# A change to a kernel

A Trainium2 kernel in raw Bass. Each change is traced through the code before it is run; then its result is given, and at the end why.

## The inputs

From the reference program:

~~~python
kernel_name = 'mk_gnn_resnorm_d4_gnn_r32_69cb88'
~~~

The reference program's inputs, by name, type and shape:

~~~text
x: float32 [3125, 128]
src: int32 [103125]
dst: int32 [103125]
edge_weight: float32 [103125]
L0_gnn_weight: float32 [128, 128]
L0_gnn_b: float32 [128]
L1_gnn_W: float32 [128, 128]
L1_gnn_att_src: float32 [4, 32]
L1_gnn_att_dst: float32 [4, 32]
L1_gnn_gat_bias: float32 [128]
L1_gnn_skip_W: float32 [128, 128]
L1_gnn_skip_b: float32 [128]
L1_gnn_ln_g: float32 [128]
L1_gnn_ln_b: float32 [128]
L2_gnn_Wq: float32 [128, 128]
L2_gnn_Wk: float32 [128, 128]
L2_gnn_Wv: float32 [128, 128]
L2_gnn_Wo: float32 [128, 128]
L3_gnn_w1_l: float32 [128, 256]
L3_gnn_w1_r: float32 [128, 256]
L3_gnn_b1: float32 [256]
L3_gnn_w2_l: float32 [256, 128]
L3_gnn_w2_r: float32 [256, 128]
L3_gnn_b2: float32 [128]
~~~

## The kernel

This version passes the check below. Parts that the changes do not touch are left out, as marked.

~~~python
from contextlib import ExitStack
import concourse.bass as bass
from concourse import mybir
F32 = mybir.dt.float32
BF16 = mybir.dt.bfloat16
I32 = mybir.dt.int32
I16 = mybir.dt.int16
ALU = mybir.AluOpType
ACT = mybir.ActivationFunctionType
AX_X = mybir.AxisListType.X
P = 128
N = 3125
D = 128
E = 103125
NT = -(-N // P)
NP = NT * P
REST = N - (NT - 1) * P
BANK = 512
CW = 400
NCW = NP // CW
# ... lines 21 to 23 left out
HEADS = 4
PAIR = 64
C = D // HEADS
# ... lines 27 to 48 left out
EXACT = 256
EPS_LN = 1e-5
# ... lines 51 to 59 left out
        self.L0_gnn_weight = ins["L0_gnn_weight"]
        self.L0_gnn_b = ins["L0_gnn_b"]
        self.L1_gnn_W = ins["L1_gnn_W"]
        self.L1_gnn_att_src = ins["L1_gnn_att_src"]
        self.L1_gnn_att_dst = ins["L1_gnn_att_dst"]
        self.L1_gnn_gat_bias = ins["L1_gnn_gat_bias"]
        self.L1_gnn_skip_W = ins["L1_gnn_skip_W"]
        self.L1_gnn_skip_b = ins["L1_gnn_skip_b"]
        self.L1_gnn_ln_g = ins["L1_gnn_ln_g"]
        self.L1_gnn_ln_b = ins["L1_gnn_ln_b"]
        self.L2_gnn_Wq = ins["L2_gnn_Wq"]
        self.L2_gnn_Wk = ins["L2_gnn_Wk"]
        self.L2_gnn_Wv = ins["L2_gnn_Wv"]
        self.L2_gnn_Wo = ins["L2_gnn_Wo"]
# ... lines 74 to 79 left out
class NormBuffers:
    def __init__(self, sb, layer):
        self.s6 = sb(f"{layer}_ln_s6", [P, NT, 6])
        self.mean = sb(f"{layer}_ln_mean", [P, NT])
        self.dif = sb(f"{layer}_ln_dif", [P, NT])
        self.var = sb(f"{layer}_ln_var", [P, NT])
        self.root = sb(f"{layer}_ln_root", [P, NT])
def edge_tables(nc, k):
    with ExitStack() as ctx:
        def sb(name, shape, dt=F32):
            return ctx.enter_context(nc.sbuf_tensor(name, shape, dt))
        def sem(name):
            return ctx.enter_context(nc.semaphore(name))
# ... lines 93 to 96 left out
        pair = sb("pair", [P, ECT, P, 2])
# ... lines 98 to 118 left out
        own = sb("own", [P, WT, 2 * P])
# ... lines 120 to 126 left out
        end = sb("end", [P, WT])
        crowd = sb("crowd", [P, WT])
        first = sb("first", [P, WT])
        more = sb("more", [P, WT])
        past = sb("past", [P, WT])
        before = sb("before", [P, WT])
        nought = sb("nought", [P, 2 * (NP - ROWS) * NP // P])
        ps = ctx.enter_context(nc.psum_tensor("ps_tab", [P, 8, BANK], F32))
# ... lines 135 to 142 left out
        block = ctx.enter_context(nc.Block())
# ... lines 144 to 220 left out
            def step(ins):
                count[0] += 1
                ins.then_inc(dve_done, 1)
                dve.wait_ge(dve_done, count[0])
# ... lines 225 to 368 left out
        def sb(name, shape, dt=F32):
            return ctx.enter_context(nc.sbuf_tensor(name, shape, dt))
        def sem(name):
            return ctx.enter_context(nc.semaphore(name))
# ... lines 373 to 376 left out
        ps = ctx.enter_context(nc.psum_tensor("bm_ps", [P, 8, BANK], F32))
        used, lows, made, copied, redo_step, redo_made, redo_used, redo_copied, redo_stored = map(
            sem, ("bm_used", "bm_lows", "bm_made", "bm_copied", "bm_redo_step", "bm_redo_made", "bm_redo_used",
                  "bm_redo_copied", "bm_redo_stored"))
        stored = [[sem(f"bm_stored{s}{h}") for h in range(2)] for s in range(2)]
        block = ctx.enter_context(nc.Block())
        WHY = "the tables' ranges lie inside the columns"
        BANKS = 4
        PER_BANK = LW // BANKS
        HALF_BANKS = BANKS // 2
        HALF_LW = LW // 2
        WIDE = 2 * SL
# ... lines 389 to 518 left out
def tile_columns(t, width=D, per_bank=4):
    return t // per_bank, (t % per_bank) * width
def flat(ps, columns=NP):
    return ps[:, :, :].rearrange("p b c -> p (b c)")[:, 0:columns]
def tiles_of(ps):
    return flat(ps).rearrange("p (t d) -> p t d", d=D)
def project(pe, ps, left, weights):
    for t in range(NT):
        b, c = tile_columns(t)
        for n, (lt, w) in enumerate(zip(left, weights)):
            last = pe.matmul(ps[:, b, c:c + D], lt[:, t * P:(t + 1) * P], w, start=n == 0, stop=True,
                             skip_group_check=n > 0)
    return last
def turn(pe, ps, nodes, ident):
    for t in range(NT):
        b, c = tile_columns(t)
        last = pe.transpose(ps[:, b, c:c + P], nodes[:, t, :], ident)
    return last
# ... lines 537 to 539 left out
        last = pe.transpose(ps[:, b, c:c + P], feats[:, t * P:(t + 1) * P], ident)
# ... lines 541 to 544 left out
class Chain:
    def __init__(self, eng, sem):
        self.eng, self.sem, self.n = eng, sem, 0
    def step(self, ins):
        self.n += 1
        ins.then_inc(self.sem, 1)
        self.eng.wait_ge(self.sem, self.n)
def normalise(dve, ch, b, src, dst, var_ready, root_ready, n):
    for t in range(NT):
        last = dve.bn_stats(b.s6[:, t, :], src[:, t, :])
# ... lines 555 to 571 left out
def normalise_rest(act, b, src, dst, var_ready, root_ready, n):
    act.wait_ge(var_ready, 2 * n - 1)
    act.activation(b.root[:], b.var[:], ACT.Sqrt).then_inc(root_ready, 1)
    act.wait_ge(var_ready, 2 * n)
    for t in range(SPLIT, NT):
        last = act.activation(dst[:, t], src[:, t], ACT.Identity, scale=b.root[:, t:t + 1], bias=b.mean[:, t:t + 1])
    last.then_inc(root_ready, 1)
# ... lines 579 to 581 left out
    rows = matrix.rearrange("(t p) c -> t p c", p=P)
# ... lines 583 to 593 left out
        def sem(what):
            return ctx.enter_context(nc.semaphore(f"{name}_{what}"))
# ... lines 596 to 599 left out
        ps = ctx.enter_context(nc.psum_tensor(f"{name}_ps", [P, 8, BANK], F32))
        loaded = [sem(f"loaded{u}") for u in range(UN)]
# ... lines 602 to 605 left out
        block = ctx.enter_context(nc.Block())
# ... lines 607 to 613 left out
        def _(sp):
            load_tiles(sp, k.count_sr, ring, used, loaded)
            if load_inv:
                sp.dma_start(inv_deg[:], k.inv_deg_d.partition_broadcast(P)).then_inc(inv_in, 16)
# ... lines 618 to 674 left out
def gcn_gat_rows(nc, k, heads, cols, e, count):
    with ExitStack() as ctx:
        def sb(name, shape, dt=F32):
            return ctx.enter_context(nc.sbuf_tensor(name, shape, dt))
        def sem(name):
            return ctx.enter_context(nc.semaphore(name))
        TWO = 2
        WIDE = TWO * P
        SUPERS = -(-NT // TWO)
        LAST = SUPERS - 1
        RINGS = 6
        BLOCKS = 2
        PIECES = -(-NT // BLOCKS)
        CUT = RINGS * BLOCKS
        ROWS = PAIR + C + 1
        FLOOR = -1.0e29
        WIDTH = D + 3 * HEADS
        GROUPS = ((0, 12), (12, 20), (20, 25))
        PLACES = (((0, 0, 3), (1, 3, 3), (2, 6, 3), (7, 9, 3)), ((0, 12, 3), (1, 15, 3), (2, 18, 2)),
                  ((4, 20, 3), (5, 23, 2)))
        PER_BANK = BANK // P
# ... lines 696 to 698 left out
        src_rows = sb("gr_src_rows", [P, HEADS, NP])
        count_t = sb("gr_count_t", [P, NT, WIDE])
# ... lines 701 to 703 left out
        XT = e_flat[:, 0:NP]
        HT = e_flat[:, NP:2 * NP]
        agg = r[:, 0, :]
        T = r[:, 1, :].rearrange("p (t d) -> p t d", d=D)
        left = e_flat[:, 0:UN * D].rearrange("p (u d) -> p u d", d=D)
        att = e_flat[:, UN * D:(UN + 2) * D].rearrange("p (s h c) -> p s h c", s=2, c=C)
        mixed = e_flat[:, (UN + 2) * D:(UN + 4) * D].rearrange("p (s h c) -> p s h c", s=2, c=C)
        ring = [src_rows[:, u, :] for u in range(HEADS)] + [
            count_t[:].rearrange("p t c -> p (t c)")[:, 0:NP]]
        gcn_w = sb("gr_gcn_w", [D, D])
        gcn_bias = sb("gr_gcn_bias", [D, 1])
        mixing = sb("gr_mixing", [D, WIDTH])
        watt = sb("gr_watt", [P, 2 * HEADS])
        eps = sb("gr_eps", [P, 1])
        norm = NormBuffers(sb, "gcn")
# ... lines 719 to 722 left out
        lift_u = sb("gr_lift_u", [P, HEADS, TWO])
        out_t = sb("gr_out_t", [P, P])
        node = sb("gr_node", [P, TWO, TWO * (C + 1)])
        ps = ctx.enter_context(nc.psum_tensor("gr_ps", [P, 8, BANK], F32))
# ... lines 727 to 733 left out
        loaded = [sem(f"gr_loaded{j}") for j in range(TWO)]
# ... lines 735 to 741 left out
        nodes_in, next_in = sem("gr_nodes_in"), sem("gr_next_in")
        block = ctx.enter_context(nc.Block())
        counts_out = k.count_sr.rearrange("(b p) c -> p b c", p=P)
        both = k.ident[0:ROWS, :].rearrange("p (q c) -> p q c", c=PAIR)[:, :, 0:C + 1]
        def need(eng, what, value):
            if not isinstance(value, int) or value > 0:
                eng.wait_ge(what, value)
        def is_super(g, which):
# ... lines 750 to 755 stand in the diff
            work(0)
            with eng.Fori(1, LAST - 1) as g:
                work(g)
            work(LAST - 1)
            work(LAST)
# ... lines 761 to 767 left out
        def _(sp):
# ... lines 769 to 775 left out
            def super_tile(g):
# ... lines 777 to 789 left out
                w = width(g) * P
                sp.dma_start(counts_out[:, :, bass.ds(g * WIDE, w)], count_t[:, :, 0:w]).then_inc(stored, 16)
# ... lines 792 to 812 stand in the diff
            sp.wait_ge(stored, SUPERS * 16)
# ... lines 814 to 824 left out
            def super_tile(g):
                for j in range(width(g)):
                    pool.wait_ge(loaded[j], g * 16 + 16)
                    own = count[:, j, bass.ds((g * TWO + j) * P, P)]
                    pool.tensor_tensor(own, own, k.ident[:], ALU.add).then_inc(looped, 1)
# ... lines 830 to 838 left out
        def _(pe):
# ... lines 840 to 860 left out
            def turn_x(n):
                pe.wait_ge(x_ready, n + 1)
                for t in range(*GROUPS[n]):
                    b, c = tile_columns(t)
                    last = pe.transpose(ps[:, b, c:c + P], k.X[:, t, :], k.ident[:])
                last.then_inc(x_turned, 1)
# ... lines 867 to 873 left out
            def turn_piece(g, h, i):
                u = g * HEADS + h
                if i == 0:
                    pe.wait_ge(ranged, u + 1)
                    need(pe, raised, u * PIECES)
                    if h == 0:
                        pe.wait_ge(taken_n, g * 5 + width(g))
                    if h == 1:
# ... lines 882 to 891 stand in the diff
                for j in range(width(g)):
# ... lines 893 to 905 left out
            def other_counts(g):
                pe.wait_ge(raised, g * (HEADS * PIECES) + PIECES)
                turn_counts(g, 1)
            def last_counts(g):
                pe.wait_ge(taken_n, g * 5 + (width(g) + 1))
# ... lines 911 to 917 stand in the diff
                u = g * HEADS + h
                pe.wait_ge(weighed, u * 2 + 1)
                need(pe, drained, u)
# ... lines 921 to 1007 left out
        def _(act):
            def mask(g, j):
                act.wait_ge(looped, g * TWO + (j + 1))
                need(act, bests, g * (2 * HEADS) - (1 - j))
# ... lines 1012 to 1021 stand in the diff
                    need(act, stored, g * 16)
                    need(act, weighed, g * (2 * HEADS) - 1)
# ... lines 1024 to 1072 left out
            def deviate(n):
                tiles = slice(*GROUPS[n])
                act.wait_ge(var_ready, n + 1)
                act.activation(norm.root[:, tiles], norm.var[:, tiles], ACT.Sqrt, scale=1.0 / D, bias=eps[:]
                               ).then_inc(root_ready, 1)
# ... lines 1078 to 1081 left out
            def take_heads(n):
                act.wait_ge(headed, n + 1)
                for b, first, tiles in PLACES[n]:
                    own = slice(first, first + tiles)
                    mixed = ps[:, b, 0:tiles * WIDTH].rearrange("p (s w) -> p s w", w=WIDTH)
                    act.activation(heads[:, :, own, 0:C].rearrange("p h s c -> p s h c"),
# ... lines 1088 to 1093 stand in the diff
                           ).then_inc(spread, 1)
            act.activation(out_t[:, 0:1], eps[:], ACT.Sqrt)
# ... lines 1096 to 1098 left out
            for b in range(NCW):
                act.wait_ge(layered, b + 1)
                act.activation(HT[:, b * CW:(b + 1) * CW], ps[:, b, 0:CW], ACT.Relu, bias=gcn_bias[:]).then_inc(rectified, 1)
            deviate(0)
            mask(0, 0)
# ... lines 1104 to 1115 stand in the diff
                for half in range(2):
                    keep_rows(h, half)
            act.activation(out_t[:, 0:1], eps[:], ACT.Exp)
            act.wait_ge(opened, 1)
            act.wait_ge(heads_out, len(GROUPS))
# ... lines 1121 to 1125 left out
        def _(dve):
# ... lines 1127 to 1168 left out
            def level(g, pair):
# ... lines 1170 to 1178 left out
                dve.wait_ge(bests, g * (2 * HEADS) + (TWO * w * pair + TWO * w))
                dve.tensor_tensor(top, best_u[:, :, 0:w], a_d8, ALU.add).then_inc(small, 1)
                dve.wait_ge(small, done + 1)
                dve.scalar_tensor_tensor(top, top, 0.2, top, ALU.mult, ALU.max).then_inc(small, 1)
                dve.wait_ge(small, done + 2)
# ... lines 1184 to 1213 stand in the diff
                    if h:
                        weigh_rest(g, h - 1)
# ... lines 1216 to 1251 left out
            best(0, 0, 0)
            best(0, 0, 1)
# ... lines 1254 to 1267 stand in the diff
        def sem(name):
            return ctx.enter_context(nc.semaphore(name))
        RING = 4
        PIECES = ((4, 0, 4), (5, 4, 4), (6, 8, 4), (4, 12, 4), (5, 16, 4), (6, 20, 4), (4, 24, 1))
        NPIECE = len(PIECES)
        FREE_AT = (0, 0, 0, 1, 2, 3, 4)
# ... lines 1274 to 1295 stand in the diff
        x_b = pair[:, 0].rearrange("p (t d) -> p t d", d=D)
        node = pair[:, 1, 0:HEADS * FULL_NODES].rearrange("p (h t c) -> p h t c", h=HEADS, c=C + 1)
        ps = ctx.enter_context(nc.psum_tensor("ar_ps", [P, 8, BANK], F32))
        loaded = [sem(f"ar_loaded{u}") for u in range(RING)]
        (big_set, left_ready, masked, scored, bounds, bounded, raised, weighed, turned, taken, summed, kept,
         held) = map(sem, ("ar_big_set", "ar_left_ready", "ar_masked", "ar_scored", "ar_bounds", "ar_bounded",
                           "ar_raised", "ar_weighed", "ar_turned", "ar_taken", "ar_summed", "ar_kept", "ar_held"))
        (w_turned, w_out, joined, joint_out, old_turned, old_out, projected, chain, nodes_used, x_b_used, var_ready,
         root_ready, mean_ready, centred, x_ready, x_turned, xt_out, query_made, query_out) = map(
# ... lines 1305 to 1310 stand in the diff
                for u in range(RING):
                    step(lap * RING + u, u, lap)
# ... lines 1313 to 1317 left out
        def _(sp):
# ... lines 1319 to 1329 left out
                    sp.wait_ge(weighed, t * 2 + (2 * RING + 2))
                    load(t + RING, u)
# ... lines 1332 to 1341 stand in the diff
            for t in range(RING):
                pool.wait_ge(query_out, min(NCW, -(-(t + 1) * P // CW)))
                copy(t, t, 0)
            pool.wait_ge(query_out, NCW)
            each_tile_of(pool, copy, 1)
        @block.tensor
        def _(pe):
# ... lines 1349 to 1361 left out
            def turn_x(n):
                pe.wait_ge(x_ready, n + 1)
                for t in range(*GROUPS[n]):
                    b, c = tile_columns(t)
                    last = pe.transpose(ps[:, b, c:c + P], k.X[:, t, :], k.ident[:])
                last.then_inc(x_turned, 1)
# ... lines 1368 to 1375 stand in the diff
                for b in range(HB):
                    cols = slice(s * HALF + b * CW, s * HALF + (b + 1) * CW)
                    last = pe.matmul(ps[:, b, 0:CW], left[:, u % RING, :], k.XT[:, cols], start=True, stop=True)
                last.then_inc(scored, 1)
            def turn_piece(t, u, i):
# ... lines 1381 to 1387 left out
                last.then_inc(turned, 1)
            def gather(t, i):
                bank, first, n = PIECES[i]
                pe.wait_ge(taken, t * NPIECE + (NPIECE + i + 1))
# ... lines 1392 to 1398 stand in the diff
            def step(t, u, lap):
                for i in range(3):
# ... lines 1401 to 1407 left out
                if exists(t, 2):
                    score(t + 2, u + 2, 0)
# ... lines 1410 to 1422 stand in the diff
            turn_x(0)
# ... lines 1424 to 1437 stand in the diff
            def mask(t, u, lap):
                act.wait_ge(loaded[u], lap * 16 + 16)
                if not isinstance(t, int) or t > 1:
                    act.wait_ge(bounds, t * 2 + 1)
                act.activation(closed[:, u % 2], counts[u], ACT.Relu, scale=-BIG, bias=big[:]).then_inc(masked, 1)
# ... lines 1443 to 1451 left out
            def step(t, u, lap):
                for i in range(3):
                    take(t, i)
                if exists(t, 2):
                    mask(t + 2, (u + 2) % RING, lap + (u + 2) // RING)
                if exists(t, 1):
# ... lines 1458 to 1471 stand in the diff
                for t in range(*GROUPS[n]):
                    last = act.activation(dst[:, t], T[:, t], ACT.Identity, scale=norm.root[:, t:t + 1],
                                          bias=norm.mean[:, t:t + 1])
                last.then_inc(ready, 1)
            def take_queries(n):
# ... lines 1477 to 1490 stand in the diff
                normalise_tiles(0, n, T, centred)
# ... lines 1492 to 1508 stand in the diff
            dve.sem_inc(weighed, 2 * RING)
            dve.sem_inc(kept, 1)
            steps = Chain(dve, chain)
# ... lines 1512 to 1527 left out
            def measure_norm(n):
                first, end = GROUPS[n]
                own = slice(first, end)
# ... lines 1531 to 1536 stand in the diff
                steps.step(dve.scalar_tensor_tensor(norm.dif[:, own], norm.dif[:, own], D / 4.0, norm.dif[:, own], ALU.mult,
                                                    ALU.mult))
                dve.tensor_tensor(norm.var[:, own], norm.var[:, own], norm.dif[:, own], ALU.add).then_inc(var_ready, 1)
# ... lines 1540 to 1574 left out
            def weigh(t, u, s):
                dve.wait_ge(raised, t * 2 + (s + 1))
                half = slice(s * HALF, (s + 1) * HALF)
                dve.tensor_tensor_reduce(out=p[:, u % 2, half], in0=p[:, u % 2, half], in1=counts[u % RING][:, half],
                                         scale=1.0, scalar=0.0, op0=ALU.mult, op1=ALU.add,
# ... lines 1580 to 1588 stand in the diff
                if exists(t, 1):
                    lowest(t + 1, u + 1, 1)
# ... lines 1591 to 1615 left out
            finish_norm(1)
            measure_norm(2)
# ... lines 1618 to 1703 stand in the diff
            return ctx.enter_context(nc.sbuf_tensor(name, shape, dt))
        def sem(name):
            return ctx.enter_context(nc.semaphore(name))
# ... lines 1707 to 1713 left out
        ps = ctx.enter_context(nc.psum_tensor("sh_ps", [P, 8, BANK], F32))
        loaded, made, hid, y_made, y_out, own_made = map(
            sem, ("sh_loaded", "sh_made", "sh_hid", "sh_y_made", "sh_y_out", "sh_own_made"))
        block = ctx.enter_context(nc.Block())
# ... lines 1718 to 1747 left out
        def _(dve):
            dve.wait_ge(y_made, 1)
            dve.tensor_copy(Y[:], tiles_of(ps)).then_inc(y_out, 1)
# ... lines 1751 to 1759 left out
def finish_sage(nc, k, agg, own_t):
    with ExitStack() as ctx:
        def sb(name, shape, dt=F32):
            return ctx.enter_context(nc.sbuf_tensor(name, shape, dt))
        def sem(name):
            return ctx.enter_context(nc.semaphore(name))
        T = sb("fs_t", [P, NT, D])
        b = NormBuffers(sb, "sage")
        ps = ctx.enter_context(nc.psum_tensor("fs_ps", [P, 8, BANK], F32))
        chain, z_ready, gated, turned, var_ready, root_ready, x_ready, stored = map(
            sem, ("fs_chain", "fs_z", "fs_gated", "fs_turned", "fs_var", "fs_root", "fs_x", "fs_stored"))
        block = ctx.enter_context(nc.Block())
# ... lines 1772 to 1780 left out
        def _(act):
            act.wait_ge(z_ready, 1)
            act.activation(agg[:], agg[:], ACT.Sigmoid).then_inc(gated, 1)
            normalise_rest(act, b, T, T, var_ready, root_ready, 1)
        @block.tensor
        def _(pe):
            pe.wait_ge(gated, 1)
            turn_back(pe, ps, agg, k.ident[:]).then_inc(turned, 1)
        @block.sync
        def _(sp):
            sp.wait_ge(x_ready, 1)
            sp.dma_start(k.out[0:(NT - 1) * P, :].rearrange("(t p) d -> p t d", p=P), T[:, 0:NT - 1, :]
                         ).then_inc(stored, 16)
            sp.dma_start(k.out[(NT - 1) * P:N, :], T[0:REST, NT - 1, :]).then_inc(stored, 16)
            sp.wait_ge(stored, 32)
# ... lines 1796 to 1800 left out
        def _(pool):
            pool.sem_clear(range(min(free), max(free) + 1))
def program(nc, ins, out):
    k = Kernel(ins, out)
    def dram(name, shape, dt=F32):
        return nc.dram_tensor(name, shape, dt, kind="Internal").ap()
# ... lines 1807 to 1815 left out
    k.inv_deg_d = dram("inv_deg_d", (NP,))
    with ExitStack() as ctx:
        def sb(name, shape, dt=F32):
            return ctx.enter_context(nc.sbuf_tensor(name, shape, dt))
        k.X = sb("X", [P, NT, D])
        k.ident = sb("ident", [P, P])
        k.zeros = sb("zeros", [P, CW], BF16)
        with ExitStack() as edges:
            def esb(name, shape, dt=F32):
                return edges.enter_context(nc.sbuf_tensor(name, shape, dt))
# ... lines 1826 to 1838 left out
        deg = sb("deg", [P, NT])
# ... lines 1840 to 1846 stand in the diff
              nc.sbuf_tensor("att_cols", [P, 3 * HEADS, NT], F32) as cols,
              nc.sbuf_tensor("exponentials", [P, NT, 2 * P], F32) as e):
# ... lines 1849 to 1857 stand in the diff
            mean_over_edges(nc, k, "sage1", k.X, agg, inv_deg, load_inv=True)
# ... lines 1859 to 1880 left out
~~~

## The check

Each version is built for the chip and then run in the instruction-level simulator with its race detector on. The run must end, and the outputs must be finite and agree with the reference within bounds. A version can fail by a data race, a semaphore race, a deadlock, NaN or inf, wrong values, a read of memory that it has not written, or a refusal by the build. The simulator fills memory that was never written with NaN and refuses most reads of bytes that still belong to an earlier tile.

## Change 1, to the kernel above

~~~diff
--- before.py
+++ after.py
@@ -750,6 +750,13 @@
             return isinstance(g, int) and g == which
         def width(g):
             return 1 if is_super(g, LAST) else TWO
+        def slot(g, h):
+            return h % TWO if is_super(g, LAST) else 0
+        def places(g, h):
+            first = slot(g, h) * P
+            return slice(first, first + (REST if is_super(g, LAST) else WIDE))
+        def rows(g):
+            return REST if is_super(g, LAST) else P
         def columns(g):
             return NP if is_super(g, LAST) else N
         def each_super(eng, work):
@@ -792,21 +799,10 @@
                 if not is_super(g, LAST):
                     for h in range(HEADS - 1):
                         store_node(g, h)
-            sp.dma_start(gcn_w[:], k.L0_gnn_weight).then_inc(weights_in, 16)
-            sp.dma_start(gcn_bias[:], k.L0_gnn_b.rearrange("(p a) -> p a", a=1)).then_inc(weights_in, 16)
-            sp.dma_start(mixing[:, 0:D], k.L1_gnn_W).then_inc(weights_in, 16)
-            for s, a in ((0, k.L1_gnn_att_src), (1, k.L1_gnn_att_dst)):
-                sp.dma_start(att[:, s].rearrange("p h c -> p (h c)"), a.rearrange("h c -> (h c)").partition_broadcast(P)
-                             ).then_inc(weights_in, 16)
             with sp.Fori(0, NT // UN) as lap:
                 for u in range(UN):
                     sp.wait_ge(gcn_used, lap * UN + (u + 1))
                     load_rows(sp, ring[u], k.weight_rs, lap * UN + u).then_inc(gcn_in[u], 16)
-            sp.dma_start(k.skip_w[:], k.L1_gnn_skip_W).then_inc(next_in, 16)
-            for n, v in enumerate((k.L1_gnn_gat_bias, k.L1_gnn_skip_b, k.L1_gnn_ln_g, k.L1_gnn_ln_b)):
-                sp.dma_start(k.vecs[:, n], v.partition_broadcast(P)).then_inc(next_in, 16)
-            for n, v in enumerate((k.L2_gnn_Wq, k.L2_gnn_Wk)):
-                sp.dma_start(k.wqk[:, n], v).then_inc(next_in, 16)
             load(0, 0)
             load(0, 1)
             each_super(sp, super_tile)
@@ -882,10 +878,12 @@
                         pe.wait_ge(taken_n, counts_done(g))
                 if i >= RINGS:
                     pe.wait_ge(raised, u * PIECES + (i - RINGS + 1))
+                n = rows(g)
                 for s in range(i * BLOCKS, min(NT, (i + 1) * BLOCKS)):
                     for j in range(width(g)):
                         c = s % BLOCKS * WIDE + j * P
-                        last = pe.transpose(ps[:, i % RINGS, c:c + P], r[:, j, s * P:(s + 1) * P], k.ident[:])
+                        last = pe.transpose(ps[:, i % RINGS, c:c + n], r[0:n, slot(g, h) + j, s * P:(s + 1) * P],
+                                            k.ident[0:n, 0:n])
                 last.then_inc(turned, 1)
             def turn_counts(g, part):
                 first, blocks = ((0, CUT), (CUT, CUT), (2 * CUT, 1))[part]
@@ -911,7 +909,8 @@
                 turn_counts(g, 2)
             def gather(g, h, s):
                 for j in range(width(g)):
-                    last = pe.matmul(ps[j * PAIR:j * PAIR + C + 1, 7, 0:P], heads[:, h, s, :], e[:, s, j * P:(j + 1) * P],
+                    c = (slot(g, h) + j) * P
+                    last = pe.matmul(ps[j * PAIR:j * PAIR + C + 1, 7, 0:rows(g)], heads[:, h, s, :], e[:, s, c:c + rows(g)],
                                      start=s == 0, stop=s == NT - 1, skip_group_check=True)
                 return last
             def gather_first(g, h):
@@ -1012,10 +1011,10 @@
                 act.activation(closed[:, j], count[:, j], ACT.Relu, scale=-BIG, bias=big[:]).then_inc(masked, 1)
             def power(g, h, i):
                 act.wait_ge(turned, (g * HEADS + h) * PIECES + (i + 1))
-                w = width(g) * P
+                w = width(g) * rows(g)
                 for s in range(i * BLOCKS, min(NT, (i + 1) * BLOCKS)):
                     c = s % BLOCKS * WIDE
-                    last = act.activation(e[:, s, 0:w], ps[:, i % RINGS, c:c + w], ACT.Exp, bias=cols[:, h, s:s + 1])
+                    last = act.activation(e[:, s, places(g, h)], ps[:, i % RINGS, c:c + w], ACT.Exp, bias=cols[:, h, s:s + 1])
                 last.then_inc(raised, 1)
             def take_counts(g, part):
                 if part == 0:
@@ -1088,6 +1087,17 @@
                                    mixed[:, :, 0:D].rearrange("p s (h c) -> p s h c", c=C), ACT.Copy)
                     last = act.activation(cols[:, :, own].rearrange("p k s -> p s k"), mixed[:, :, D:WIDTH], ACT.Copy)
                 last.then_inc(heads_out, 1)
+            act.dma_start(gcn_w[:], k.L0_gnn_weight).then_inc(weights_in, 16)
+            act.dma_start(gcn_bias[:], k.L0_gnn_b.rearrange("(p a) -> p a", a=1)).then_inc(weights_in, 16)
+            act.dma_start(mixing[:, 0:D], k.L1_gnn_W).then_inc(weights_in, 16)
+            for s, a in ((0, k.L1_gnn_att_src), (1, k.L1_gnn_att_dst)):
+                act.dma_start(att[:, s].rearrange("p h c -> p (h c)"), a.rearrange("h c -> (h c)").partition_broadcast(P)
+                             ).then_inc(weights_in, 16)
+            act.dma_start(k.skip_w[:], k.L1_gnn_skip_W).then_inc(next_in, 16)
+            for n, v in enumerate((k.L1_gnn_gat_bias, k.L1_gnn_skip_b, k.L1_gnn_ln_g, k.L1_gnn_ln_b)):
+                act.dma_start(k.vecs[:, n], v.partition_broadcast(P)).then_inc(next_in, 16)
+            for n, v in enumerate((k.L2_gnn_Wq, k.L2_gnn_Wk, k.L2_gnn_Wv, k.L2_gnn_Wo)):
+                act.dma_start(k.wjoin[:, n], v).then_inc(next_in, 16)
             act.wait_ge(set_up, 3)
             act.wait_ge(watt_step, 3)
             act.activation(wide_watt[:], watt[:, 0:HEADS].unsqueeze(2).to_broadcast([P, HEADS, P]), ACT.Copy, scale=0.8
@@ -1104,12 +1114,12 @@
             take_x(0)
             deviate(1)
             take_heads(0)
-            mask(0, 1)
             take_x(1)
             deviate(2)
             keep_rows(0, 0)
             take_x(2)
             keep_rows(0, 1)
+            mask(0, 1)
             take_heads(1)
             take_heads(2)
             for h in range(1, HEADS):
@@ -1184,30 +1194,31 @@
                 dve.scalar_tensor_tensor(floor_u[:, hs, 0:w], top, -1.25, a_d2, ALU.mult, ALU.add).then_inc(small, 1)
                 dve.wait_ge(small, done + 3)
                 dve.tensor_tensor(lift_u[:, hs, 0:w], floor_u[:, hs, 0:w], a_d8, ALU.add).then_inc(levelled, 1)
+            def slot_free(g, h):
+                return 1 if is_super(g, LAST) and h else 0
             def span(g, h):
                 u = g * HEADS + h
-                need(dve, turned, u * PIECES)
+                need(dve, turned, (u - slot_free(g, h)) * PIECES)
                 dve.wait_ge(levelled, g * TWO + (h // TWO + 1))
                 n = columns(g)
                 for j in range(width(g)):
-                    last = dve.tensor_scalar(r[:, j, 0:n], src_rows[:, h, 0:n], lift_u[:, h, j:j + 1],
+                    last = dve.tensor_scalar(r[:, slot(g, h) + j, 0:n], src_rows[:, h, 0:n], lift_u[:, h, j:j + 1],
                                              floor_u[:, h, j:j + 1], ALU.add, ALU.max)
                 last.then_inc(ranged, 1)
-            def weigh(g, first, last):
-                w = width(g) * P
-                part = e[:, first:last, 0:w]
-                dve.scalar_tensor_tensor(part, part, 1.0, count_t[:, first:last, 0:w], ALU.min, ALU.mult
+            def weigh(g, h, first, last):
+                part = e[:, first:last, places(g, h)]
+                dve.scalar_tensor_tensor(part, part, 1.0, count_t[:, first:last, places(g, 0)], ALU.min, ALU.mult
                                          ).then_inc(weighed, 1)
             def weigh_first(g, h):
                 dve.wait_ge(raised, (g * HEADS + h) * PIECES + RINGS)
                 if h == 0:
                     dve.wait_ge(taken_n, g * 5 + width(g))
-                weigh(g, 0, CUT)
+                weigh(g, h, 0, CUT)
             def weigh_rest(g, h):
                 dve.wait_ge(raised, (g * HEADS + h) * PIECES + PIECES)
                 if h == 0:
                     dve.wait_ge(taken_n, counts_done(g))
-                weigh(g, CUT, NT)
+                weigh(g, h, CUT, NT)
             def super_tile(g):
                 for h in range(HEADS):
                     span(g, h)
@@ -1254,14 +1265,31 @@
             best(0, 1, 0)
             best(0, 1, 1)
             level(0, 0)
-            each_super(dve, super_tile)
-            weigh_rest(LAST, HEADS - 1)
-            dve.wait_ge(next_in, 7 * 16)
+            super_tile(0)
+            with dve.Fori(1, LAST - 1) as g:
+                super_tile(g)
+            super_tile(LAST - 1)
+            span(LAST, 0)
+            weigh_rest(LAST - 1, HEADS - 1)
+            best(LAST, 2, 0)
+            span(LAST, 1)
+            weigh_first(LAST, 0)
+            best(LAST, 3, 0)
+            level(LAST, 1)
+            weigh_rest(LAST, 0)
+            span(LAST, 2)
+            weigh_first(LAST, 1)
+            weigh_rest(LAST, 1)
+            span(LAST, 3)
+            for h in range(2, HEADS):
+                weigh_first(LAST, h)
+                weigh_rest(LAST, h)
+            dve.wait_ge(next_in, 9 * 16)
             dve.wait_ge(turned_n, counts_done(LAST))
             dve.wait_ge(masked, LAST * TWO + 1)
             dve.tensor_tensor(count[:, 0].rearrange("p (t d) -> p t d", d=D), k.X[:],
                               k.vecs[:, 3].unsqueeze(1).to_broadcast([P, NT, D]), ALU.add)
-def attend_rows(nc, k, acc_t, z, deg, pair):
+def attend_rows(nc, k, deg, pair):
     with ExitStack() as ctx:
         def sb(name, shape, dt=F32):
             return ctx.enter_context(nc.sbuf_tensor(name, shape, dt))
@@ -1274,22 +1302,33 @@
         LAPS = NT // RING - 1
         GROUPS = ((0, 12), (12, 20), (20, 25))
         CHUNKS = ((0, 1, 2), (3, 4, 5), (6, 7))
-        CHUNK_BANK = (0, 1, 2, 3, 4, 7, 5, 6)
+        CHUNK_BANK = (0, 1, 2, 3, 4, 7, 4, 7)
+        PER_BANK = BANK // D
+        VALUES = -(-NT // PER_BANK)
+        VALUES_FIRST = 3
+        NG = len(GROUPS)
+        SHARE = 15
         QN = sb("ar_qn", [P, NP])
         more = sb("ar_counts", [P, RING - 2, NP])
         counts = [more[:, 0], more[:, 1], pair[:, 0], pair[:, 1]]
         left = sb("ar_left", [P, RING, P])
         closed = sb("ar_closed", [P, 2, NP], BF16)
         big = sb("ar_big", [P, 1])
-        eps = sb("ar_eps", [P, 1])
+        eps = sb("ar_eps", [P, 2])
         spare = sb("ar_spare", [P, 1])
         p = sb("ar_p", [P, 2, NP])
         low_u = sb("ar_low_u", [P, 2, 2])
         low = sb("ar_low", [P, 2, 1])
         z_u = sb("ar_z_u", [P, 2, 2])
         pt = sb("ar_pt", [P, NPIECE, BANK])
-        wqk_t = sb("ar_wqk_t", [D, 2, D])
-        joint = sb("ar_joint", [D, D])
+        turned_w = sb("ar_turned_w", [D, 3, D])
+        joint = sb("ar_joint", [D, 2, D])
+        values = sb("ar_values", [P, NT, D])
+        mixed = sb("ar_mixed", [P, NT, D])
+        z = sb("ar_z", [P, 2])
+        inv_t = sb("ar_inv_t", [NT, P])
+        most = sb("ar_most", [P, 1])
+        most_all = sb("ar_most_all", [1, 1])
         inv = sb("ar_inv", [P, HEADS, NT])
         norm = NormBuffers(sb, "gat")
         T = p[:, 0].rearrange("p (t d) -> p t d", d=D)
@@ -1305,6 +1344,9 @@
             sem, ("ar_w_turned", "ar_w_out", "ar_joined", "ar_joint_out", "ar_old_turned", "ar_old_out", "ar_projected",
                   "ar_chain", "ar_nodes_used", "ar_x_b_used", "ar_var", "ar_root", "ar_mean", "ar_centred", "ar_x_ready",
                   "ar_x_turned", "ar_xt_out", "ar_query_made", "ar_query_out"))
+        (values_made, values_out, mixed_step, mixed_done, deg_ready, deg_turned, deg_copied, deg_stored) = map(
+            sem, ("ar_values_made", "ar_values_out", "ar_mixed_step", "ar_mixed_done", "ar_deg_ready", "ar_deg_turned",
+                  "ar_deg_copied", "ar_deg_stored"))
         block = ctx.enter_context(nc.Block())
         def each_tile_of(eng, step, first=0):
             with eng.Fori(first, LAPS) as lap:
@@ -1332,10 +1374,14 @@
             for t in range(LAPS * RING, NT - RING):
                 sp.wait_ge(weighed, t * 2 + (2 * RING + 2))
                 load(t + RING, t % RING)
+            sp.wait_ge(deg_copied, 1)
+            sp.dma_start(k.inv_deg_d.rearrange("(t p) -> t p", p=P), inv_t[:]).then_inc(deg_stored, 16)
+            sp.wait_ge(deg_stored, 16)
         @block.gpsimd
         def _(pool):
             pool.memset(big[:], BIG).then_inc(big_set, 1)
-            pool.memset(eps[:], EPS_LN).then_inc(big_set, 1)
+            pool.memset(eps[:, 0:1], EPS_LN).then_inc(big_set, 1)
+            pool.memset(eps[:, 1:2], EPS_LN / 4).then_inc(big_set, 1)
             def copy(t, u, lap):
                 pool.wait_ge(scored, t * 2 + 2)
                 pool.tensor_copy(left[:, u, :], QN[:, bass.ds(t * P, P)]).then_inc(left_ready, 1)
@@ -1368,8 +1414,15 @@
             def queries(n):
                 pe.wait_ge(xt_out, n + 1)
                 for b in CHUNKS[n]:
-                    pe.matmul(ps[:, CHUNK_BANK[b], 0:CW], joint[:], k.XT[:, b * CW:(b + 1) * CW], start=True, stop=True
+                    pe.matmul(ps[:, CHUNK_BANK[b], 0:CW], joint[:, 0], k.XT[:, b * CW:(b + 1) * CW], start=True, stop=True
                               ).then_inc(query_made, 1)
+            def make_values(j):
+                if j > 3:
+                    pe.wait_ge(values_out, j - 3)
+                for t in range(j * PER_BANK, min(NT, (j + 1) * PER_BANK)):
+                    last = pe.matmul(ps[:, 4 + j % 4, t % PER_BANK * D:(t % PER_BANK + 1) * D], k.XT[:, t * P:(t + 1) * P],
+                                     joint[:, 1], start=True, stop=True)
+                last.then_inc(values_made, 1)
             def score(t, u, s):
                 pe.wait_ge(left_ready, t + 1)
                 pe.wait_ge(bounds, t * 2 + (s + 2))
@@ -1392,7 +1445,7 @@
                 if i == 0:
                     pe.wait_ge(kept, t + 1)
                 for j in range(n):
-                    last = pe.matmul(ps[:, 7, 0:P], k.X[:, first + j, :], pt[:, i, j * P:(j + 1) * P],
+                    last = pe.matmul(ps[:, 7, 0:D], pt[:, i, j * P:(j + 1) * P], values[:, first + j, :],
                                      start=first + j == 0, stop=first + j == NT - 1, skip_group_check=True)
                 if i == NPIECE - 1:
                     last.then_inc(summed, 1)
@@ -1410,13 +1463,14 @@
                 turn_piece(t, u, 6)
                 for i in range(3, NPIECE):
                     gather(t, i)
-            for n in range(2):
-                last = pe.transpose(ps[:, 7, n * D:(n + 1) * D], k.wqk[:, n], k.ident[:])
+            for n in range(3):
+                last = pe.transpose(ps[:, 7, n * D:(n + 1) * D], k.wjoin[:, n], k.ident[:])
             last.then_inc(w_turned, 1)
             for n in range(len(GROUPS)):
                 turn_old(n)
             pe.wait_ge(w_out, 1)
-            pe.matmul(ps[:, 7, 2 * D:3 * D], wqk_t[:, 0], wqk_t[:, 1], start=True, stop=True).then_inc(joined, 1)
+            pe.matmul(ps[:, 7, 0:D], turned_w[:, 0], turned_w[:, 1], start=True, stop=True)
+            pe.matmul(ps[:, 7, D:2 * D], turned_w[:, 2], k.wjoin[:, 3], start=True, stop=True).then_inc(joined, 1)
             for n in range(len(GROUPS)):
                 skip(n)
             pe.wait_ge(joint_out, 1)
@@ -1424,14 +1478,32 @@
             queries(0)
             turn_x(1)
             queries(1)
-            pe.wait_ge(query_out, 5)
+            turn_x(2)
+            pe.wait_ge(query_out, 4)
             score(0, 0, 0)
-            turn_x(2)
+            pe.wait_ge(query_out, 6)
             queries(2)
+            pe.wait_ge(xt_out, NG)
             score(0, 0, 1)
+            pe.wait_ge(query_out, NCW)
+            for j in range(VALUES_FIRST):
+                make_values(j)
             score(1, 1, 0)
-            pe.wait_ge(query_out, NCW)
+            for j in range(VALUES_FIRST, VALUES):
+                make_values(j)
+            pe.wait_ge(values_out, VALUES)
             each_tile_of(pe, step)
+            pe.wait_ge(kept, NT + 1)
+            pe.wait_ge(deg_ready, 2)
+            pe.transpose(ps[0:NT, 7, 0:P], deg[:], k.ident[:])
+            pe.transpose(ps[0:1, 7, P:2 * P], most[:], k.ident[:]).then_inc(deg_turned, 1)
+            pe.wait_ge(taken, NT * NPIECE + NPIECE)
+            for n in range(NG):
+                pe.wait_ge(x_ready, NG + n + 1)
+                for t in range(*GROUPS[n]):
+                    b, c = tile_columns(t)
+                    last = pe.transpose(ps[:, b, c:c + P], k.X[:, t, :], k.ident[:])
+                last.then_inc(x_turned, 1)
         @block.scalar
         def _(act):
             act.sem_inc(taken, NPIECE)
@@ -1458,14 +1530,14 @@
                     raise_halves(t + 1, u + 1)
                 for i in range(3, NPIECE):
                     take(t, i)
-            def take_turned(n, turned_by, out):
+            def take_turned(n, turned_by, out, before=0):
                 first, end = GROUPS[n]
-                act.wait_ge(turned_by, n + 1)
+                act.wait_ge(turned_by, before + n + 1)
                 act.activation(k.XT[:, first * P:end * P], flat(ps)[:, first * P:end * P], ACT.Copy).then_inc(out, 1)
             def deviate(layer, n):
                 tiles = slice(*GROUPS[n])
                 act.wait_ge(var_ready, layer * len(GROUPS) + n + 1)
-                act.activation(norm.root[:, tiles], norm.var[:, tiles], ACT.Sqrt, scale=1.0 / D, bias=eps[:]
+                act.activation(norm.root[:, tiles], norm.var[:, tiles], ACT.Sqrt, scale=1.0 / D, bias=eps[:, 0:1]
                                ).then_inc(root_ready, 1)
             def normalise_tiles(layer, n, dst, ready):
                 act.wait_ge(mean_ready, layer * len(GROUPS) + n + 1)
@@ -1477,14 +1549,20 @@
                 for b in CHUNKS[n]:
                     act.wait_ge(query_made, b + 1)
                     act.activation(QN[:, b * CW:(b + 1) * CW], ps[:, CHUNK_BANK[b], 0:CW], ACT.Copy).then_inc(query_out, 1)
-            act.wait_ge(big_set, 2)
-            act.activation(spare[:], eps[:], ACT.Sqrt)
+            def take_values(j):
+                first, end = j * PER_BANK, min(NT, (j + 1) * PER_BANK)
+                act.wait_ge(values_made, j + 1)
+                act.activation(values[:, first:end].rearrange("p t d -> p (t d)"), ps[:, 4 + j % 4, 0:(end - first) * D],
+                               ACT.Copy).then_inc(values_out, 1)
+            act.wait_ge(big_set, 3)
+            act.activation(spare[:], eps[:, 0:1], ACT.Sqrt)
             act.wait_ge(w_turned, 1)
-            act.activation(wqk_t[:].rearrange("p n d -> p (n d)"), ps[:, 7, 0:2 * D], ACT.Copy).then_inc(w_out, 1)
+            act.activation(turned_w[:].rearrange("p n d -> p (n d)"), ps[:, 7, 0:3 * D], ACT.Copy).then_inc(w_out, 1)
             for n in range(len(GROUPS)):
                 take_turned(n, old_turned, old_out)
             act.wait_ge(joined, 1)
-            act.activation(joint[:], ps[:, 7, 2 * D:3 * D], ACT.Copy, scale=-float(D) ** -0.5).then_inc(joint_out, 1)
+            act.activation(joint[:, 0], ps[:, 7, 0:D], ACT.Copy, scale=-float(D) ** -0.5)
+            act.activation(joint[:, 1], ps[:, 7, D:2 * D], ACT.Copy, scale=0.5).then_inc(joint_out, 1)
             mask(0, 0, 0)
             for n in range(len(GROUPS)):
                 deviate(0, n)
@@ -1492,17 +1570,32 @@
             mask(1, 1, 0)
             deviate(1, 0)
             normalise_tiles(1, 0, k.X, x_ready)
+            deviate(1, 1)
             take_turned(0, x_turned, xt_out)
-            deviate(1, 1)
             take_queries(0)
+            deviate(1, 2)
             take_turned(1, x_turned, xt_out)
-            deviate(1, 2)
             take_queries(1)
             take_turned(2, x_turned, xt_out)
-            act.activation(spare[:], eps[:], ACT.Exp)
             take_queries(2)
+            act.activation(spare[:], eps[:, 0:1], ACT.Exp)
+            for j in range(VALUES_FIRST):
+                take_values(j)
             raise_halves(0, 0)
+            for j in range(VALUES_FIRST, VALUES):
+                take_values(j)
             each_tile_of(act, step)
+            act.activation(spare[:], eps[:, 0:1], ACT.Sqrt)
+            act.wait_ge(var_ready, 2 * NG + 1)
+            act.activation(norm.root[:], norm.var[:], ACT.Sqrt, scale=1.0 / D, bias=eps[:, 1:2]).then_inc(root_ready, 1)
+            act.wait_ge(mean_ready, 2 * NG + 1)
+            for n, (first, end) in enumerate(GROUPS):
+                for t in range(max(first, SHARE), end):
+                    last = act.activation(k.X[:, t], mixed[:, t], ACT.Identity, scale=norm.root[:, t:t + 1],
+                                          bias=norm.mean[:, t:t + 1])
+            last.then_inc(x_ready, 1)
+            for n in range(NG):
+                take_turned(n, x_turned, xt_out, NG)
         @block.vector
         def _(dve):
             dve.sem_inc(bounds, 2)
@@ -1531,6 +1624,8 @@
                 for t in range(first, end):
                     last = dve.bn_stats(norm.s6[:, t, :], T[:, t, :])
                 steps.step(last)
+                spread_norm(own)
+            def spread_norm(own):
                 dve.tensor_tensor(norm.mean[:, own], norm.s6[:, own, 1], norm.s6[:, own, 4], ALU.add)
                 dve.tensor_tensor(norm.dif[:, own], norm.s6[:, own, 1], norm.s6[:, own, 4], ALU.subtract)
                 steps.step(dve.tensor_tensor(norm.var[:, own], norm.s6[:, own, 2], norm.s6[:, own, 5], ALU.add))
@@ -1580,9 +1675,18 @@
                                          accum_out=z_u[:, u % 2, s:s + 1]).then_inc(weighed, 1)
             def keep(t, u):
                 dve.wait_ge(weighed, t * 2 + (2 * RING + 2))
-                dve.tensor_copy(z[:, bass.ds(t, 1), :], z_u[:, u % 2].unsqueeze(1))
+                dve.tensor_scalar(z[:, 0:1], z_u[:, u % 2, 0:1], z_u[:, u % 2, 1:2], 1e-30, ALU.add, ALU.max
+                                  ).then_inc(mixed_step, 1)
+                dve.wait_ge(mixed_step, t * 3 + 1)
+                dve.reciprocal(z[:, 1:2], z[:, 0:1]).then_inc(mixed_step, 1)
+                dve.wait_ge(mixed_step, t * 3 + 2)
                 dve.wait_ge(summed, t + 1)
-                dve.tensor_copy(acc_t[:, bass.ds(t * P, P)], ps[:, 7, 0:P]).then_inc(kept, 1)
+                own = mixed[:, bass.ds(t, 1), :]
+                dve.scalar_tensor_tensor(own, ps[:, 7, 0:D].unsqueeze(1), z[:, 1:2], k.X[:, bass.ds(t, 1), :], ALU.mult,
+                                         ALU.add).then_inc(kept, 1)
+                dve.wait_ge(kept, t + 2)
+                dve.bn_stats(norm.s6[:, bass.ds(t, 1), :].rearrange("p t c -> p (t c)"),
+                             own.rearrange("p t d -> p (t d)")).then_inc(mixed_step, 1)
             def measure(t, u):
                 dve.tensor_reduce(deg[:, bass.ds(t, 1)], counts[u % RING], AX_X, ALU.add)
             def step(t, u, lap):
@@ -1618,86 +1722,36 @@
             centre(1, 2)
             finish_norm(2)
             lowest(0, 0, 0)
-            measure(0, 0)
             lowest(0, 0, 1)
             bound(0, 0)
+            measure(0, 0)
             weigh(0, 0, 0)
             weigh(0, 0, 1)
             lowest(1, 1, 0)
             measure(1, 1)
             each_tile_of(dve, step)
-            dve.wait_ge(kept, NT + 1)
-def finish_attention(nc, k, acc_t, z, deg):
-    with ExitStack() as ctx:
-        def sb(name, shape, dt=F32):
-            return ctx.enter_context(nc.sbuf_tensor(name, shape, dt))
-        def sem(name):
-            return ctx.enter_context(nc.semaphore(name))
-        wv = sb("fa_wv", [D, D])
-        wo = sb("fa_wo", [D, D])
-        wv_t = sb("fa_wv_t", [D, D])
-        wvo = sb("fa_wvo", [D, D])
-        inv = sb("fa_inv", [P, NT])
-        inv_t = sb("fa_inv_t", [NT, P])
-        most = sb("fa_most", [P, 1])
-        most_all = sb("fa_most_all", [1, 1])
-        T = sb("fa_t", [P, NT, D])
-        b = NormBuffers(sb, "att")
-        ps = ctx.enter_context(nc.psum_tensor("fa_ps", [P, 8, BANK], F32))
-        loaded, joined, copied, projected, chain, var_ready, root_ready, x_ready, x_turned = map(
-            sem, ("fa_loaded", "fa_joined", "fa_copied", "fa_projected", "fa_chain", "fa_var", "fa_root", "fa_x",
-                  "fa_turned"))
-        deg_ready, deg_turned, deg_copied, stored = map(sem, ("fa_deg_ready", "fa_deg_turned", "fa_deg_copied",
-                                                               "fa_stored"))
-        block = ctx.enter_context(nc.Block())
-        @block.sync
-        def _(sp):
-            sp.dma_start(wv[:], k.L2_gnn_Wv).then_inc(loaded, 16)
-            sp.dma_start(wo[:], k.L2_gnn_Wo).then_inc(loaded, 16)
-            sp.wait_ge(deg_copied, 1)
-            sp.dma_start(k.inv_deg_d.rearrange("(t p) -> t p", p=P), inv_t[:]).then_inc(stored, 16)
-            sp.wait_ge(stored, 16)
-        @block.tensor
-        def _(pe):
-            pe.wait_ge(loaded, 32)
-            pe.transpose(ps[:, 0, 0:D], wv[:], k.ident[:]).then_inc(joined, 1)
-            pe.wait_ge(deg_ready, 2)
-            pe.transpose(ps[0:NT, 7, 0:P], deg[:], k.ident[:])
-            pe.transpose(ps[0:1, 7, P:2 * P], most[:], k.ident[:]).then_inc(deg_turned, 1)
-            pe.wait_ge(copied, 1)
-            pe.matmul(ps[:, 1, 0:D], wv_t[:], wo[:], start=True, stop=True).then_inc(joined, 1)
-            pe.wait_ge(copied, 2)
-            project(pe, ps, [acc_t], [wvo[:]]).then_inc(projected, 1)
-            pe.wait_ge(x_ready, 1)
-            turn(pe, ps, k.X, k.ident[:]).then_inc(x_turned, 1)
-        @block.scalar
-        def _(act):
-            for n, joint in enumerate((wv_t, wvo)):
-                act.wait_ge(joined, n + 1)
-                act.activation(joint[:], ps[:, n, 0:D], ACT.Copy).then_inc(copied, 1)
-            normalise_rest(act, b, T, k.X, var_ready, root_ready, 1)
-            act.wait_ge(x_turned, 1)
-            act.activation(k.XT[:, 0:NP], flat(ps), ACT.Copy)
-        @block.vector
-        def _(dve):
-            ch = Chain(dve, chain)
+            dve.wait_ge(mixed_step, NT * 3)
+            spread_norm(slice(0, NT))
             dve.tensor_reduce(most[:], deg[:], AX_X, ALU.max).then_inc(deg_ready, 1)
+            dve.wait_ge(root_ready, 2 * NG + 1)
+            steps.step(dve.reciprocal(norm.root[:], norm.root[:]))
+            dve.scalar_tensor_tensor(norm.mean[:], norm.mean[:], -0.5, norm.root[:], ALU.mult, ALU.mult
+                                     ).then_inc(mean_ready, 1)
+            dve.wait_ge(mean_ready, 2 * NG + 1)
+            for n, (first, end) in enumerate(GROUPS):
+                for t in range(first, min(end, SHARE)):
+                    last = dve.tensor_scalar(k.X[:, t, :], mixed[:, t, :], norm.root[:, t:t + 1], norm.mean[:, t:t + 1],
+                                             ALU.mult, ALU.add)
+                if first < SHARE:
+                    last.then_inc(x_ready, 1)
             dve.wait_ge(deg_ready, 1)
-            ch.step(dve.tensor_scalar(deg[:], deg[:], 1.0, None, ALU.max))
+            steps.step(dve.tensor_scalar(deg[:], deg[:], 1.0, None, ALU.max))
             dve.reciprocal(deg[:], deg[:]).then_inc(deg_ready, 1)
             dve.wait_ge(deg_turned, 1)
             dve.tensor_copy(inv_t[:], ps[0:NT, 7, 0:P]).then_inc(deg_copied, 1)
-            ch.step(dve.tensor_reduce(most_all[:], ps[0:1, 7, P:2 * P], AX_X, ALU.max))
-            ch.step(dve.tensor_scalar(most_all[:], most_all[:], float(EXACT), None, ALU.is_gt))
-            ch.step(dve.tensor_copy(k.many[:], most_all[:]))
-            ch.step(dve.tensor_tensor(inv[:], z[:, :, 0], z[:, :, 1], ALU.add))
-            ch.step(dve.tensor_scalar(inv[:], inv[:], 1e-30, None, ALU.max))
-            ch.step(dve.reciprocal(inv[:], inv[:]))
-            dve.wait_ge(projected, 1)
-            ch.step(dve.tensor_tensor(T[:], tiles_of(ps), inv[:].unsqueeze(2).to_broadcast([P, NT, D]), ALU.mult))
-            ch.step(dve.scalar_tensor_tensor(T[:], k.X[:], 2.0, T[:], ALU.mult, ALU.add))
-            normalise(dve, ch, b, T[:], k.X[:], var_ready, root_ready, 1)
-            dve.sem_inc(x_ready, 1)
+            steps.step(dve.tensor_reduce(most_all[:], ps[0:1, 7, P:2 * P], AX_X, ALU.max))
+            steps.step(dve.tensor_scalar(most_all[:], most_all[:], float(EXACT), None, ALU.is_gt))
+            steps.step(dve.tensor_copy(k.many[:], most_all[:]))
 def sage_hidden(nc, k, agg, Y, own_t):
     with ExitStack() as ctx:
         def sb(name, shape, dt=F32):
@@ -1840,7 +1894,7 @@
         k.many = sb("many", [1, 1], I32)
         k.skip_w = sb("skip_w", [D, D])
         k.vecs = sb("vecs", [P, 4, D])
-        k.wqk = sb("wqk", [D, 2, D])
+        k.wjoin = sb("wjoin", [D, 4, D])
         k.last_node = sb("last_node", [P, HEADS, C + 1])
         pair = sb("count_pair", [P, 2, NP])
         with (nc.sbuf_tensor("heads", [P, HEADS, NT, C + 1], F32) as heads,
@@ -1849,9 +1903,7 @@
             gcn_gat_rows(nc, k, heads, cols, e, pair)
         clear_semaphores(nc)
         k.XT = sb("XT", [P, NP])
-        with nc.sbuf_tensor("acc_t", [P, NP], F32) as acc_t, nc.sbuf_tensor("att_z", [P, NT, 2], F32) as z:
-            attend_rows(nc, k, acc_t, z, deg, pair)
-            finish_attention(nc, k, acc_t, z, deg)
+        attend_rows(nc, k, deg, pair)
         clear_semaphores(nc)
         inv_deg, own_t = pair[:, 0], pair[:, 1]
         with nc.sbuf_tensor("Y", [P, NT, D], F32) as Y, nc.sbuf_tensor("agg3", [P, NP], F32) as agg:
~~~

### Trace

1. The hunks in order.
 - GAT helpers: `slot`, `places`, `rows` for super 12 (LAST).
 - SP loses the weight loads. ACT issues them instead, on `weights_in` (5 DMAs) and `next_in` (now 9), with `k.wjoin` [D,4,D].
 - `turn_piece`, `gather`, `power`, `span`, `weigh`: super 12 uses 53 rows and alternating halves of `r` and `e`.
 - `mask(0, 1)` moves later on ACT, and super 12 is unrolled on DVE.
 - `attend_rows`: `CHUNK_BANK` tail becomes 4, 7. New `values`, `mixed`, `z`, `inv_t`, `turned_w`, a wider `joint`, and eight semaphores.
 - PE: three weight transposes, two joins, reordered queries, `make_values` in banks 4–7, and `gather` on `values`.
 - Tail: deg transposes, a last turn of `k.X`, the norm split at `SHARE = 15`.
 - `finish_attention` is removed; `keep` now normalises each tile.

2. GAT shapes. NT = 25, REST = 3125 − 3072 = 53, SUPERS = 13. For g = 12, h = 1: `r[0:53, 1, ...]` with identity `[0:53, 0:53]` gives a [128, 53] output at `c:c+53`. `power` writes `e[:, s, 128:181]`, `weigh` pairs it with `count_t[..., 0:53]`, and the matmul writes 53 columns of bank 7. The shapes agree. Any wider unseen drain would find columns left by super 11, which are finite.

3. Can `span(LAST, h)` overwrite a slot that PE is still turning? h = 0 waits `turned` 48·13, so super 11 is finished. h = 1 (u = 49) waits 48·13 and writes slot 1 while PE reads slot 0. h = 2 waits 49·13, so head 0 is finished. `need(dve, turned, (u - slot_free(g, h)) * PIECES)` closes this.

4. Unrolled DVE order. The weighs run (11,3) rest, (12,0) first, (12,0) rest, (12,1) first, and so on, so `weighed` keeps its 2u+1, 2u+2 meaning. `span(LAST, 2)` needs `levelled` 26, and `level(LAST, 1)` precedes it. `level` needs `bests` 96+4, and both remaining `best` calls come first. The body of `super_tile` is partly left out; nothing printed contradicts the order.

5. Loads on ACT. Five DMAs still give `weights_in` 80. `next_in` receives 1+4+4 = 9, matching `dve.wait_ge(next_in, 9 * 16)`. Wq, Wk, Wv and Wo all reach `wjoin` before the block ends.

6. Space in `attend_rows`: shown persistent buffers are about 57.7 KB, including `pair` and `XT`, and locals about 123.3 KB. The total of about 181 KB is far under about 208 KiB. In GAT the growth is 1024 bytes.

7. Query banks. `turn_x(2)` uses banks 5 and 6. Chunks 6 and 7 reuse banks 4 and 7 after `query_out` 6, so chunks 4 and 5 are out. `score(0,0,0)` writes banks 0–3 after `query_out` 4. These reuses are ordered.

8. ACT order around `deviate`. `deviate(1,1)` and `deviate(1,2)` need DVE variances. The printed DVE lines show no dependence on `take_turned`, so no cycle appears. The first-round `x_ready` total is 3: ACT's group 0, then DVE's two groups, the first of which needs the `root_ready` that ACT issues after group 0.

9. Values. `make_values(0..2)` uses banks 4–6, j = 3 uses bank 7 after `query_out` 8, and j = 4 waits `values_out` 1. PE waits `values_out` 7 before the tile loop turns pieces. PE's `score(1,1,0)` needs `bounds` 4; the DVE's two `lowest` calls do not appear to need later values.

10. `keep`. `mixed_step` rises three per tile and the waits are 3t+1 and 3t+2. `kept` starts at 1 and the wait t+2 covers the write of `mixed` before `bn_stats`. `z` is rewritten only after that wait, and the operands have one PSUM input. Algebra: X + 0.5·attention with EPS/4 is the halved 2X + attention, so the normalised result is equal.

11. The last turn of `k.X`. First-round `x_ready` is 3. Second round: DVE increments under `if first < SHARE`, for groups starting at 0 and 12, so twice. ACT writes tiles 15–19, then 20–24, and its `last.then_inc(x_ready, 1)` stands outside the group loop, so once. Final value: 6. PE waits `NG + n + 1`: 4, 5, 6.

12. Can wait 4 be met by ACT before DVE has tiles 0–11? PE first runs `pe.wait_ge(deg_ready, 2)`. The second increment is on `dve.reciprocal(deg[:], deg[:])`, after DVE's fifteen tiles in its program. The Trainium skill's PSUM page calls the VectorE queue strict FIFO, and the increment fires on completion; so DVE's two increments are in, and tiles 0–14 are safe. The suspicion on group 0 closes.

13. Group 1, n = 1: PE waits 5 and reads `k.X[:, t, :]` for t = 12..19. After step 12 `x_ready` is already 3+2 = 5 without ACT. Tiles 15–19 are written by `act.activation(k.X[:, t], mixed[:, t], ACT.Identity, ...)`, whose only signal is the sixth increment, after tile 24. Does another PE wait cover ACT? `taken` NT·7+7 is raised in ACT's tile loop, before the final Sqrt; `deg_ready` and `kept` come from DVE. DVE's `root_ready` wait reaches only ACT's Sqrt, ahead of these writes. Nothing orders ACT's writes of tiles 15–19 with PE's transposes.

14. Group 2 waits 6 and therefore has ACT. Whether stale data is actually read depends on timing: ACT's ten activations carry two pointer operands each, against fifteen short DVE operations. The missing order does not depend on it. ACT's and DVE's increments of `x_ready` are also mutually unordered.

15. The remaining tail: `deg` is transposed after its reciprocal, and `most` was reduced before the clamp. Bank 7 is free after `kept` NT+1. `inv_t` is copied before its DMA. These hold.

16. Weighing: the early hunks trace clean. The one fault is the group 1 wait of 5, which DVE's two increments satisfy alone while ACT still owns tiles 15–19 of `k.X`. The forecast is a data race on `k.X` between ScalarE writes and TensorE reads, with a semaphore race on `x_ready` as second choice.

Verdict before the run: it fails with a data race (chance of passing: 8 in 100).

### Result

The version failed with a data race.

~~~text
RaceCondition: Single-core race (core 0)
READ(X) without proper synchronization with prior op WRITE(X) which is Activation instruction #2156, but this READ is only synchronized with Activation instructions through #2155.
Prior Instruction I-7425 : ACT Activation wait:S[ar_mean]>=7 out=[dt.float32@X_set+1920:[[3200, 128], [1, 128]]] in=[dt.float32@ar_mixed_set+1920:[[3200, 128], [1, 128]], dt.float32@gat_ln_mean_set+15:[[25, 128], [1, 1]], dt.float32@gat_ln_root_set+15:[[25, 128], [1, 1]], 0] func=ActivationFunctionType.Identity 
Current Instruction I-7017 :  PE Matmult out=[dt.float32@ar_ps_set+1920:[[4096, 128], [1, 128]]] in=[dt.float32@ident_set:[[128, 128], [1, 128]], dt.float32@X_set+1920:[[3200, 128], [1, 128]]] start_tensor_calc=True stop_tensor_calc=True is_transpose=True tile_size=(128, 128) tile_position=(0, 0) 
~~~

## Trying a fix

Step 13 found it: offset 1920 of `X` is tile 1920 / 128 = 15, ScalarE's first. Instruction #2156 writes it under `ar_mean` >= 7; PE knows ScalarE only through #2155. The repair tried here makes PE count ScalarE's sole increment, the sixth of `x_ready`, before group 1.

~~~diff
--- before.py
+++ after.py
@@ -1499,6 +1499,6 @@
             pe.transpose(ps[0:1, 7, P:2 * P], most[:], k.ident[:]).then_inc(deg_turned, 1)
             pe.wait_ge(taken, NT * NPIECE + NPIECE)
+            pe.wait_ge(x_ready, 2 * NG)
             for n in range(NG):
-                pe.wait_ge(x_ready, NG + n + 1)
                 for t in range(*GROUPS[n]):
                     b, c = tile_columns(t)
~~~

The total is 3 + 2 + 1 = 6, so one wait for 2 * NG counts every increment from both engines, in whichever order they arrive, before any tile is turned. No later increment is left uncounted. Neither engine needs `x_turned` before its increments, and `deg_turned` is raised earlier, so no cycle appears. The remaining risk is a fault hidden behind this one, in the last copies to `k.XT`, the later layers or the numerical comparison. Chance of passing: 84 in 100.

The patched version passed the check.

The run confirms that the full count orders ScalarE's writes before the turn; the patched version was not run on a chip. It cures the race but adds order: group 0 needed only VectorE and group 1 not tiles 20 to 24, so their overlap with ScalarE's tail is given up. "ScalarE's sole increment" holds for the second round only: `normalise_tiles(1, 0, k.X, x_ready)` raises it too. "The sixth", in step 13 as well, is its place in the count by listing: it may arrive fourth, fifth or sixth, so only the full count includes it for certain. "Neither engine needs `x_turned`" is too wide: ScalarE's second-round increment follows `take_turned(0, x_turned, xt_out)` and its two fellows, which wait for the first-round counts; only the second-round counts are unneeded.

## Why change 1 failed

The deciding rule is the code's: a count on a semaphore that two engines raise does not say which one raised it, unless the value cannot be reached without the increment that the reader needs. Here only the full total of 6 is such a value for ScalarE's second-round increment. Before the change the final turn of `k.X` waited on one signal, `dve.sem_inc(x_ready, 1)`, placed after `normalise`, whose left-out lines likely wait for ScalarE's share.

The Trainium skill's architecture page says that engines run in parallel, ordered only by semaphores, so a chip could transpose old `X` into `k.XT`; whether its timing does is not shown.

The trace in hindsight. The forecast of a data race was right, and step 13 decided it. Step 12 rightly cleared group 0's data through `deg_ready`. The total of 3 first-round increments in steps 8 and 11 rests partly on left-out lines; the message fits it, and the patched version's wait for 6 was met. Steps 2, 4 and 7 also lean on unprinted lines. The patched version's one wait counts all six; no report of a semaphore race was shown.

To carry over. When a change splits one buffer's tiles between two engines that raise one semaphore, check for each reader's wait value whether the count can reach it while a tile that the reader is about to read is still unwritten by either engine, and if so whether another wait covers that tile, as `deg_ready` does for group 0.
